# Reordered prologue loads, a one-read turn for the normalised input, and a rescheduled main loop with the second norm split from the feed-forward

A Trainium2 kernel in Tile, reviewed for correctness before it was run.

## The reference

~~~python
import numpy as np
import jax
import jax.numpy as jnp
def _softmax(x, axis=-1):
    return jax.nn.softmax(x, axis=axis)
def _gelu(x):
    return jax.nn.gelu(x, approximate=True)
def _silu(x):
    return jax.nn.silu(x)
def _sigmoid(x):
    return jax.nn.sigmoid(x)
def _layernorm(x, axis=-1, eps=1e-05):
    m = jnp.mean(x, axis=axis, keepdims=True)
    v = jnp.var(x, axis=axis, keepdims=True)
    return (x - m) / jnp.sqrt(v + eps)
def _scatter_add(tgt, idx, src, axis=0):
    return tgt.at[idx].add(src)
def _segment_sum(src, seg, n):
    return jax.ops.segment_sum(src, seg, n)
kernel_name = 'mk_seq_preln_d1_jaxref_r2_288565'
def setup_inputs(seed: int=0):
    np.random.seed(seed)
    _w = jnp.asarray
    def _L0_attn_setup():
        import jax, jax.numpy as jnp
        import numpy as np
        D_MODEL = 512
        N_HEADS = 16
        D_HEAD = D_MODEL // N_HEADS
        EPS = 1e-05
        def _forward(x, ln_g, ln_b, W_qkv, b_qkv, W_gate, b_gate, W_proj, b_proj):
            B, T, D = x.shape
            H, d = (N_HEADS, D_HEAD)
            mu = jnp.mean(x, axis=-1, keepdims=True)
            var = jnp.mean((x - mu) ** 2, axis=-1, keepdims=True)
            x_norm = (x - mu) * jax.lax.rsqrt(var + EPS) * ln_g + ln_b
            qkv = x_norm @ W_qkv + b_qkv
            q, k, v = jnp.split(qkv, 3, axis=-1)
            gate = jax.nn.sigmoid(x @ W_gate + b_gate)
            gate = gate / (jnp.mean(gate, axis=-1, keepdims=True) + EPS)
            q = (q * gate).reshape(B, T, H, d)
            k = (k * gate).reshape(B, T, H, d)
            v = v.reshape(B, T, H, d)
            q = jax.nn.relu(q.astype(jnp.float32)) ** 2 + EPS
            k = jax.nn.relu(k.astype(jnp.float32)) ** 2 + EPS
            v = v.astype(jnp.float32)
            qT = jnp.transpose(q, (1, 0, 2, 3))
            kT = jnp.transpose(k, (1, 0, 2, 3))
            vT = jnp.transpose(v, (1, 0, 2, 3))
            def step(carry, inp):
                kv_s, k_s = carry
                q_t, k_t, v_t = inp
                kv_s = kv_s + k_t[..., :, None] * v_t[..., None, :]
                k_s = k_s + k_t
                num = jnp.einsum('bhd,bhdm->bhm', q_t, kv_s)
                den = jnp.einsum('bhd,bhd->bh', q_t, k_s)[..., None] + EPS
                return ((kv_s, k_s), num / den)
            init = (jnp.zeros((B, H, d, d), jnp.float32), jnp.zeros((B, H, d), jnp.float32))
            _, outT = jax.lax.scan(step, init, (qT, kT, vT))
            out = jnp.transpose(outT, (1, 0, 2, 3)).astype(x.dtype).reshape(B, T, D)
            return out @ W_proj + b_proj
        key = jax.random.key(seed)
        ks = jax.random.split(key, 7)
        B, T = (4, 1024)
        s = 1.0 / np.sqrt(D_MODEL)
        return {'x': jax.random.normal(ks[0], (B, T, D_MODEL), dtype=jnp.float32), 'ln_g': jnp.ones((D_MODEL,), jnp.float32), 'ln_b': jnp.zeros((D_MODEL,), jnp.float32), 'W_qkv': jax.random.normal(ks[1], (D_MODEL, 3 * D_MODEL), jnp.float32) * s, 'b_qkv': jnp.zeros((3 * D_MODEL,), jnp.float32), 'W_gate': jax.random.normal(ks[2], (D_MODEL, D_MODEL), jnp.float32) * s, 'b_gate': jnp.zeros((D_MODEL,), jnp.float32), 'W_proj': jax.random.normal(ks[3], (D_MODEL, D_MODEL), jnp.float32) * s, 'b_proj': jnp.zeros((D_MODEL,), jnp.float32)}
    _L0_attn_in = _L0_attn_setup()
    def _L0_ffn_setup():
        import jax, jax.numpy as jnp
        import numpy as np
        D_MODEL, D_FF, RANK = (512, 2048, 128)
        B, S = (4, 2048)
        key = jax.random.key(seed)
        ks = jax.random.split(key, 7)
        return {'x': jax.random.normal(ks[0], (B, S, D_MODEL), dtype=jnp.float32), 'U1': jax.random.normal(ks[1], (D_MODEL, RANK), dtype=jnp.float32) * 0.02, 'V1': jax.random.normal(ks[2], (RANK, D_FF), dtype=jnp.float32) * 0.02, 'b1': jnp.zeros((D_FF,), dtype=jnp.float32), 'U2': jax.random.normal(ks[3], (D_FF, RANK), dtype=jnp.float32) * 0.02, 'V2': jax.random.normal(ks[4], (RANK, D_MODEL), dtype=jnp.float32) * 0.02, 'b2': jnp.zeros((D_MODEL,), dtype=jnp.float32)}
    _L0_ffn_in = _L0_ffn_setup()
    _d = {'L0_attn_x': _L0_attn_in['x'], 'L0_attn_ln_g': _L0_attn_in['ln_g'], 'L0_attn_ln_b': _L0_attn_in['ln_b'], 'L0_attn_W_qkv': _L0_attn_in['W_qkv'], 'L0_attn_b_qkv': _L0_attn_in['b_qkv'], 'L0_attn_W_gate': _L0_attn_in['W_gate'], 'L0_attn_b_gate': _L0_attn_in['b_gate'], 'L0_attn_W_proj': _L0_attn_in['W_proj'], 'L0_attn_b_proj': _L0_attn_in['b_proj'], 'L0_ffn_U1': _L0_ffn_in['U1'], 'L0_ffn_V1': _L0_ffn_in['V1'], 'L0_ffn_b1': _L0_ffn_in['b1'], 'L0_ffn_U2': _L0_ffn_in['U2'], 'L0_ffn_V2': _L0_ffn_in['V2'], 'L0_ffn_b2': _L0_ffn_in['b2']}
    _x0 = _d['L0_attn_x']
    _d['L0_attn_x'] = jax.random.normal(jax.random.fold_in(jax.random.key(seed), 1), (4, 2048, 512), dtype=_x0.dtype)
    del _x0
    return _d
def reference(L0_attn_x, L0_attn_ln_g, L0_attn_ln_b, L0_attn_W_qkv, L0_attn_b_qkv, L0_attn_W_gate, L0_attn_b_gate, L0_attn_W_proj, L0_attn_b_proj, L0_ffn_U1, L0_ffn_V1, L0_ffn_b1, L0_ffn_U2, L0_ffn_V2, L0_ffn_b2):
    def _L0_attn_ref(x, ln_g, ln_b, W_qkv, b_qkv, W_gate, b_gate, W_proj, b_proj):
        import jax, jax.numpy as jnp
        import numpy as np
        D_MODEL = 512
        N_HEADS = 16
        D_HEAD = D_MODEL // N_HEADS
        EPS = 1e-05
        def _forward(x, ln_g, ln_b, W_qkv, b_qkv, W_gate, b_gate, W_proj, b_proj):
            B, T, D = x.shape
            H, d = (N_HEADS, D_HEAD)
            mu = jnp.mean(x, axis=-1, keepdims=True)
            var = jnp.mean((x - mu) ** 2, axis=-1, keepdims=True)
            x_norm = (x - mu) * jax.lax.rsqrt(var + EPS) * ln_g + ln_b
            qkv = x_norm @ W_qkv + b_qkv
            q, k, v = jnp.split(qkv, 3, axis=-1)
            gate = jax.nn.sigmoid(x @ W_gate + b_gate)
            gate = gate / (jnp.mean(gate, axis=-1, keepdims=True) + EPS)
            q = (q * gate).reshape(B, T, H, d)
            k = (k * gate).reshape(B, T, H, d)
            v = v.reshape(B, T, H, d)
            q = jax.nn.relu(q.astype(jnp.float32)) ** 2 + EPS
            k = jax.nn.relu(k.astype(jnp.float32)) ** 2 + EPS
            v = v.astype(jnp.float32)
            qT = jnp.transpose(q, (1, 0, 2, 3))
            kT = jnp.transpose(k, (1, 0, 2, 3))
            vT = jnp.transpose(v, (1, 0, 2, 3))
            def step(carry, inp):
                kv_s, k_s = carry
                q_t, k_t, v_t = inp
                kv_s = kv_s + k_t[..., :, None] * v_t[..., None, :]
                k_s = k_s + k_t
                num = jnp.einsum('bhd,bhdm->bhm', q_t, kv_s)
                den = jnp.einsum('bhd,bhd->bh', q_t, k_s)[..., None] + EPS
                return ((kv_s, k_s), num / den)
            init = (jnp.zeros((B, H, d, d), jnp.float32), jnp.zeros((B, H, d), jnp.float32))
            _, outT = jax.lax.scan(step, init, (qT, kT, vT))
            out = jnp.transpose(outT, (1, 0, 2, 3)).astype(x.dtype).reshape(B, T, D)
            return out @ W_proj + b_proj
        return _forward(x, ln_g, ln_b, W_qkv, b_qkv, W_gate, b_gate, W_proj, b_proj)
    def _L0_ffn_ref(x, U1, V1, b1, U2, V2, b2):
        import jax, jax.numpy as jnp
        import numpy as np
        D_MODEL, D_FF, RANK = (512, 2048, 128)
        B, S = (4, 2048)
        P = jnp.einsum('bsd,dr->bsr', x, U1)
        H = jax.nn.gelu(jnp.einsum('bsr,rf->bsf', P, V1) + b1)
        Q = jnp.einsum('bsf,fr->bsr', H, U2)
        return jnp.einsum('bsr,rd->bsd', Q, V2) + b2
    x = L0_attn_x
    x = x + _L0_attn_ref(_layernorm(x, axis=-1), L0_attn_ln_g, L0_attn_ln_b, L0_attn_W_qkv, L0_attn_b_qkv, L0_attn_W_gate, L0_attn_b_gate, L0_attn_W_proj, L0_attn_b_proj)
    x = x + _L0_ffn_ref(_layernorm(x, axis=-1), L0_ffn_U1, L0_ffn_V1, L0_ffn_b1, L0_ffn_U2, L0_ffn_V2, L0_ffn_b2)
    return x
_drawn_inputs = setup_inputs
def setup_inputs(seed=0):
    import zlib
    import numpy as np
    out = dict(_drawn_inputs(seed))
    spreads = {'L0_attn_ln_g': (1.0, 0.2),
     'L0_attn_ln_b': (0.0, 0.1),
     'L0_attn_b_qkv': (0.0, 0.1),
     'L0_attn_b_gate': (0.0, 0.8),
     'L0_attn_b_proj': (0.0, 0.1),
     'L0_ffn_b1': (0.0, 0.8),
     'L0_ffn_b2': (0.0, 0.594)}
    factors = {'L0_ffn_U1': 5.451, 'L0_ffn_V1': 5.467, 'L0_ffn_U2': 3.935, 'L0_ffn_V2': 4.232}
    for name, (base, spread) in spreads.items():
        noise = np.random.default_rng([zlib.crc32(name.encode()), seed]).standard_normal(out[name].shape)
        drawn = base * np.exp(spread * noise) if base else spread * noise
        out[name] = jnp.asarray(drawn.astype(out[name].dtype))
    for name, factor in factors.items():
        out[name] = (out[name] * factor).astype(out[name].dtype)
    return out
~~~

## The kernel before

This version passed the check below.

~~~python
from contextlib import ExitStack
import concourse.bass as bass
import concourse.tile as tile
from concourse import mybir
from concourse._compat import with_exitstack
from concourse.masks import make_identity, make_upper_triangular
F32 = mybir.dt.float32
AF = mybir.ActivationFunctionType
ALU = mybir.AluOpType
AX = mybir.AxisListType
P = 128
EPS = 1e-5
@with_exitstack
def tile_linear_attention_block(
    ctx: ExitStack,
    tc: tile.TileContext,
    x: bass.AP,
    ln_g: bass.AP,
    ln_b: bass.AP,
    w_qkv: bass.AP,
    b_qkv: bass.AP,
    w_gate: bass.AP,
    b_gate: bass.AP,
    w_proj: bass.AP,
    b_proj: bass.AP,
    u1: bass.AP,
    v1: bass.AP,
    b1: bass.AP,
    u2: bass.AP,
    v2: bass.AP,
    b2: bass.AP,
    out: bass.AP,
):
    nc = tc.nc
    B, T, D = x.shape
    DH = 32
    H = D // DH
    NK = D // P
    HG = P // DH
    FF = v1.shape[1]
    NF = FF // P
    R = u1.shape[1]
    NJ = 4
    BT = NJ * P
    NC = B * T // P
    NBLK = NC // NJ
    SEQ = T // P
    assert D == 512 and R == P and T % BT == 0
    xf = x.flatten_outer_dims()
    of = out.flatten_outer_dims()
    const = ctx.enter_context(tc.tile_pool(name="const", bufs=1))
    xp = ctx.enter_context(tc.tile_pool(name="xp", bufs=17))
    work = ctx.enter_context(tc.tile_pool(name="work", bufs=1))
    psum = ctx.enter_context(tc.tile_pool(name="psum", bufs=1, space=bass.MemoryType.PSUM))
    dram = ctx.enter_context(tc.tile_pool(name="dram", bufs=1, space=bass.MemoryType.DRAM))
    def bank(name):
        return psum.tile([P, 512], F32, tag="bank", bufs=6, name=name)
    x_of = {}
    def load_x(c):
        t = xp.tile([P, D], F32, tag="x", name=f"x_{c}")
        nc.sync.dma_start(t, xf[bass.ts(c, P), :])
        x_of[c] = t
    def columns(src, n, name):
        t = const.tile([P, n], F32, tag=name, name=name)
        nc.scalar.dma_start(t, src.rearrange("(k p) -> p k", p=P))
        return t
    def weights(src, name, cols=1):
        k, n = src.shape[0] // P, src.shape[1]
        t = const.tile([P, k, n], F32, tag=name, name=name)
        step = max(1, k // 4)
        pieces = []
        for m in range(cols):
            at = slice(m * n // cols, (m + 1) * n // cols)
            for c in range(0, k, step):
                pieces.append(
                    lambda c=c, at=at: nc.sync.dma_start(
                        t[:, c : c + step, at],
                        src[c * P : (c + step) * P, at].rearrange("(k p) n -> p k n", p=P),
                    )
                )
        return t, pieces
    def load(pieces):
        for piece in pieces:
            piece()
    load_x(0)
    g_col = columns(ln_g, NK, "g_col")
    b_col = columns(ln_b, NK, "b_col")
    def row(src, tag, bufs, name):
        t = work.tile([1, D], F32, tag=tag, bufs=bufs, name=name)
        nc.scalar.dma_start(t, src.unsqueeze(0))
        return t
    bg_one = row(b_gate, "a", 4, "bg_one")
    bqkv_one = [row(b_qkv[bass.ts(n, D)], "a", 4, f"bqkv_one_{n}") for n in range(3)]
    bp_one = row(b_proj, "oT", 1, "bp_one")
    b2_one = row(b2, "pT", 1, "b2_one")
    b1_col = columns(b1, NF, "b1_col")
    wg, pieces = weights(w_gate, "wg")
    load(pieces)
    for c in range(1, NJ):
        load_x(c)
    wqkv, pieces = weights(w_qkv, "wqkv", cols=3)
    load(pieces)
    load_x(NJ)
    wp, pieces = weights(w_proj, "wp")
    load(pieces)
    for c in range(NJ + 1, NJ + 2):
        load_x(c)
    u1_sb, pieces = weights(u1, "u1_sb")
    load(pieces)
    v1_sb, pieces = weights(v1, "v1_sb")
    load(pieces)
    u2_sb, pieces = weights(u2, "u2_sb")
    load(pieces)
    v2_sb, pieces = weights(v2, "v2_sb")
    load(pieces)
    ident = const.tile([P, P], F32, tag="ident", name="ident")
    make_identity(nc, ident)
    causal = const.tile([P, P], F32, tag="causal", name="causal")
    make_upper_triangular(nc, causal, val=1.0, diag=True)
    own_head = const.tile([P, P], F32, tag="own_head", name="own_head")
    nc.gpsimd.memset(own_head, 0.0)
    for r in range(HG):
        nc.gpsimd.memset(own_head[r * DH : (r + 1) * DH, r * DH : (r + 1) * DH], 1.0)
    keep = const.tile([P, NK, P + 1], F32, tag="keep", name="keep")
    nc.gpsimd.memset(keep, 1.0)
    nc.gpsimd.memset(keep[:, :, 0:1], 0.0)
    eps_col = const.tile([P, 1], F32, tag="eps_col", name="eps_col")
    nc.gpsimd.memset(eps_col, EPS)
    def new_moments(name):
        return work.tile([P, NJ, nc.vector.BN_AGGR_DIM], F32, tag="mv", bufs=5, name=name)
    def moments(src, mv, j):
        st = work.tile([P, nc.vector.BN_STATS_DIM], F32, tag="st", bufs=4, name="st")
        nc.vector.bn_stats(st, src)
        nc.vector.bn_aggr(mv[:, j, :], st)
    def inverse_deviation(var, tag, name):
        n = var.shape[-1]
        sd = work.tile([P, NJ], F32, tag="sd", bufs=4, name=f"sd_{name}")
        nc.scalar.activation(sd[:, 0:n], var, AF.Sqrt, bias=eps_col)
        rs = work.tile([P, NJ], F32, tag=tag, bufs=5, name=f"{tag}_{name}")
        nc.vector.reciprocal(rs[:, 0:n], sd[:, 0:n])
        return rs[:, 0:n]
    def normalizer(mean, rs, name):
        n = rs.shape[-1]
        shift = work.tile([P, NJ], F32, tag="shift", bufs=6, name=f"shift_{name}")
        nc.vector.scalar_tensor_tensor(shift[:, 0:n], mean, -1.0, rs, ALU.mult, ALU.mult)
        return rs, shift
    def normalized(src, norm, j, name):
        t = work.tile([P, D], F32, tag="xn", bufs=2, name=name)
        rs, shift = norm
        nc.scalar.activation(
            t, src, AF.Identity, scale=rs[:, j : j + 1], bias=shift[:, j : j + 1]
        )
        return t
    def features_first(src, name):
        ps = bank(name)
        for k in range(NK):
            nc.tensor.transpose(ps[:, bass.ts(k, P)], src[:, bass.ts(k, P)], ident)
        return ps.rearrange("p (g t) -> p g t", t=P)
    NQ = P // DH
    def turned(src, to, name, order="k t"):
        st = work.tile([P, NQ, P], F32, tag="blocks", bufs=3, name=f"blocks_{name}")
        nc.vector.transpose(
            st.rearrange(f"p j ({order}) -> p k j t", t=DH),
            src.rearrange("p (k j m) -> p k j m", k=NK, m=DH),
        )
        dr = dram.tile([P, NQ, P], F32, tag="dr", bufs=6, name=f"dr_{name}")
        nc.sync.dma_start(dr, st)
        for i in range(NQ):
            nc.sync.dma_start(
                to[:, i].rearrange("p a b -> p (a b)"),
                dr[i * DH : (i + 1) * DH].rearrange("m j f -> j m f"),
            )
    first_norm = {}
    def first_norm_factors(chunks, mv):
        at = slice(chunks[0] % NJ, chunks[-1] % NJ + 1)
        name = str(chunks[0])
        rs = inverse_deviation(mv[:, at, 1], "rs_o", name)
        norm = normalizer(mv[:, at, 0], rs, f"o{name}")
        inner = work.tile([P, NJ], F32, tag="inner", bufs=2, name=f"inner_{name}")
        inner = inner[:, 0 : len(chunks)]
        nc.vector.tensor_tensor(inner, mv[:, at, 1], rs, ALU.mult)
        nc.vector.tensor_tensor(inner, inner, rs, ALU.mult)
        scale = inverse_deviation(inner, "scale", name)
        for n, c in enumerate(chunks):
            first_norm[c] = norm, n, scale[:, n : n + 1]
    xlT_of = {}
    def normalize_chunk(c):
        norm, n, _ = first_norm[c]
        xl = normalized(x_of[c], norm, n, f"xl_{c}")
        t = work.tile([P, NQ, DH, NK], F32, tag="xlT", bufs=NJ, name=f"xlT_{c}")
        xlT_of[c] = t
        if c < NJ:
            ps = features_first(xl, f"ps_xl_{c}")
            nc.scalar.copy(
                t.rearrange("p i t k -> p k (i t)"), ps
            )
        else:
            turned(xl, t, f"xl_{c}", "t k")
    def project(c, w, col, name):
        ps = bank(name)
        for k in range(NK):
            nc.tensor.matmul(
                ps,
                xlT_of[c][:, :, :, k].rearrange("p i t -> p (i t)"),
                w[:, k, col : col + D],
                start=(k == 0),
                stop=(k == NK - 1),
            )
        return ps
    def temp(name):
        return work.tile([P, D], F32, tag="tmp", bufs=2, name=name)
    def gate_of(c):
        ps = project(c, wg, 0, f"ps_g_{c}")
        gate = work.tile([P, D], F32, tag="gate", bufs=NJ, name=f"gate_{c}")
        nc.vector.tensor_add(gate, ps, bg_row)
        total = work.tile([P, 1], F32, tag="total", bufs=NJ, name=f"total_{c}")
        nc.scalar.activation(gate, gate, AF.Sigmoid, accum_out=total)
        rg = work.tile([P, 1], F32, tag="rg", bufs=NJ, name=f"rg_{c}")
        return gate, total, rg
    def gate_factor(total, rg):
        nc.vector.tensor_scalar(rg, total, 1.0 / D, EPS, ALU.mult, ALU.add)
        nc.vector.reciprocal(rg, rg)
    def squares_of(c, n, gate, rg):
        ps = project(c, wqkv, n * D, f"ps_qk_{c}_{n}")
        t = temp(f"qk_{c}_{n}")
        nc.vector.scalar_tensor_tensor(
            t, ps, first_norm[c][2], bqkv_row[:, n * D : (n + 1) * D], ALU.mult, ALU.add
        )
        nc.vector.scalar_tensor_tensor(t, t, 0.0, gate, ALU.max, ALU.mult)
        sq = work.tile([P, D], F32, tag="qk"[n], bufs=2, name=f"{'qk'[n]}_{c}")
        nc.scalar.activation(sq, t, AF.Square, scale=rg)
        return sq
    def values_of(c):
        scale = first_norm[c][2]
        ps = project(c, wqkv, 2 * D, f"ps_v_{c}")
        v = work.tile([P, D], F32, tag="v", bufs=2, name=f"v_{c}")
        nc.vector.scalar_tensor_tensor(
            v, ps, scale, bqkv_row[:, 2 * D : 3 * D], ALU.mult, ALU.add
        )
        return v
    state = {"S": None, "sums": None, "bank": None}
    def turn_queries(c, q):
        nc.scalar.activation(q, q, AF.Identity, bias=eps_col)
        qT = work.tile([P, NQ, NK, DH], F32, tag="qT", bufs=2, name=f"qT_{c}")
        turned(q, qT, f"q_{c}")
        return qT
    def turn_keys(c, k):
        t = work.tile([P, NQ, NK, DH], F32, tag="kq", name=f"kq_{c}")
        turned(k, t, f"k_{c}")
        nc.gpsimd.tensor_scalar_add(k, k, EPS)
        return t
    def sums_of(c, kq, qT):
        kT = work.tile([P, NK, P + 1], F32, tag="kT", bufs=2, name=f"kT_{c}")
        if c % SEQ == 0:
            nc.gpsimd.memset(kT[:, :, 0:1], 0.0)
        else:
            nc.gpsimd.tensor_copy(kT[:, :, 0:1], state["sums"][:, :, P : P + 1])
        nc.scalar.activation(
            kT[:, :, 1 : P + 1].rearrange("p k (i t) -> p k i t", t=DH),
            kq.rearrange("p i k t -> p k i t"),
            AF.Identity,
            bias=eps_col,
        )
        sums = work.tile([P, NK, P + 1], F32, tag="sums", bufs=2, name=f"sums_{c}")
        flat = "p g t -> p (g t)"
        nc.vector.tensor_tensor_scan(
            sums.rearrange(flat),
            keep.rearrange(flat),
            kT.rearrange(flat),
            0.0,
            ALU.mult,
            ALU.add,
        )
        state["sums"] = sums
        qs = work.tile([P, NK, P], F32, tag="qsum", name=f"qsum_{c}")
        nc.gpsimd.tensor_mul(
            qs.rearrange("p k (i t) -> p k i t", t=DH),
            qT.rearrange("p i k t -> p k i t"),
            sums[:, :, 1 : P + 1].rearrange("p k (i t) -> p k i t", t=DH),
        )
        return kT, qs
    def scores_of(c, qT, kT):
        ps = [bank(f"ps_a_{c}_{r}") for r in range(HG)]
        for g in range(NK):
            for r in range(HG):
                rows = slice(r * DH, (r + 1) * DH)
                nc.tensor.matmul(
                    ps[r][:, bass.ts(g, P)],
                    kT[rows, g, 1 : P + 1],
                    qT[rows, :, g, :],
                    start=True,
                    stop=True,
                )
        scores = []
        for r in range(HG):
            a = work.tile([P, NK, P], F32, tag="a", bufs=4, name=f"a_{c}_{r}")
            nc.vector.tensor_tensor(
                a,
                ps[r].rearrange("p (g t) -> p g t", t=P),
                causal.unsqueeze(1).to_broadcast([P, NK, P]),
                ALU.mult,
            )
            scores.append(a)
        return scores
    def inverse_denominators(c, qs):
        back = work.tile([P, H, DH], F32, tag="back", name=f"back_{c}")
        nc.vector.transpose(back.rearrange("p n d -> p (n d)"), qs.rearrange("p g t -> p (g t)"))
        den = work.tile([P, H], F32, tag="den", bufs=2, name=f"den_{c}")
        nc.vector.reduce_sum(den, back, axis=AX.X)
        nc.vector.tensor_scalar_add(den, den, EPS)
        nc.vector.reciprocal(den, den)
        inv = work.tile([P, NK, P], F32, tag="inv", bufs=2, name=f"inv_{c}")
        nc.vector.transpose(
            inv.rearrange("p g t -> p (g t)"), den.unsqueeze(2).to_broadcast([P, H, DH])
        )
        return inv
    def weighted(c, scores, qT, k, v, inv):
        S = state["S"]
        first = c % SEQ == 0
        num = bank(f"ps_n_{c}")
        if not first:
            for g in range(NK):
                nc.tensor.matmul(
                    num[:, bass.ts(g, P)],
                    S[:, g, :],
                    qT[:, :, g, :],
                    start=(g == 0),
                    stop=False,
                    skip_group_check=True,
                )
        for g in range(NK):
            for r in range(HG):
                h = g * HG + r
                nc.tensor.matmul(
                    num[r * DH : (r + 1) * DH, bass.ts(g, P)],
                    v[:, h * DH : (h + 1) * DH],
                    scores[r][:, g, :],
                    start=first and g == 0,
                    stop=True,
                    skip_group_check=True,
                )
        oT = work.tile([P, NK, P], F32, tag="oT", name=f"oT_{c}")
        nc.vector.tensor_tensor(oT, num.rearrange("p (g t) -> p g t", t=P), inv, ALU.mult)
        if c % SEQ != SEQ - 1:
            if first:
                state["bank"] = psum.tile([P, 512], F32, tag="S", name=f"ps_S_{c}")
            for g in range(NK):
                nc.tensor.matmul(
                    state["bank"][:, bass.ts(g, P)],
                    k[:, bass.ts(g, P)],
                    v[:, bass.ts(g, P)],
                    start=first and g == 0,
                    stop=True,
                    skip_group_check=True,
                )
            new = work.tile([P, NK, P], F32, tag="S", bufs=2, name=f"S_{c}")
            nc.vector.tensor_tensor(
                new,
                state["bank"].rearrange("p (g e) -> p g e", e=P),
                own_head.unsqueeze(1).to_broadcast([P, NK, P]),
                ALU.mult,
            )
            state["S"] = new
        return oT
    def project_out(c, oT, mv):
        ps = bank(f"ps_p_{c}")
        for g in range(NK):
            nc.tensor.matmul(ps, oT[:, g, :], wp[:, g, :], start=(g == 0), stop=(g == NK - 1))
        xt = x_of[c]
        nc.vector.tensor_add(xt, ps, xt)
        moments(xt, mv, c % NJ)
    def feed_forward(b, mv):
        rs = inverse_deviation(mv[:, :, 1], "rs_f", str(b))
        norm = normalizer(mv[:, :, 0], rs, f"f{b}")
        held = {"h": {}}
        x2T = work.tile([P, NJ, NQ, NK, DH], F32, tag="x2T", name=f"x2T_{b}")
        def normalize(j):
            xt = x_of[b * NJ + j]
            x2 = normalized(xt, norm, j, f"x2_{b}_{j}")
            nc.gpsimd.tensor_add(xt, xt, b2_row)
            turned(x2, x2T[:, j], f"x2_{b}_{j}")
        def down():
            ps = bank(f"ps_P_{b}")
            for k in range(NK):
                nc.tensor.matmul(
                    ps,
                    u1_sb[:, k, :],
                    x2T[:, :, :, k, :].rearrange("p j i t -> p (j i) t"),
                    start=(k == 0),
                    stop=(k == NK - 1),
                )
            held["p"] = work.tile([P, BT], F32, tag="pT", name=f"pT_{b}")
            nc.vector.tensor_copy(held["p"], ps)
            held["q"] = psum.tile([P, BT], F32, tag="acc", name=f"ps_Q_{b}")
        def hidden(f):
            ps = bank(f"ps_h_{b}_{f}")
            nc.tensor.matmul(ps, v1_sb[:, 0, bass.ts(f, P)], held["p"], start=True, stop=True)
            h = work.tile([P, BT], F32, tag="h", bufs=3, name=f"h_{b}_{f}")
            nc.scalar.activation(h, ps, AF.Gelu_apprx_tanh, bias=b1_col[:, f : f + 1])
            held["h"][f] = h
        def gather(f):
            nc.tensor.matmul(
                held["q"], u2_sb[:, f, :], held["h"].pop(f), start=(f == 0), stop=(f == NF - 1)
            )
        def both(f):
            if f < NF:
                hidden(f)
            if f >= 2:
                gather(f - 2)
            if f == NF + 1:
                held["qs"] = work.tile([P, BT], F32, tag="qs", name=f"qs_{b}")
                nc.vector.tensor_copy(held["qs"], held["q"])
        def up(j):
            c = b * NJ + j
            ps = bank(f"ps_u_{c}")
            nc.tensor.matmul(ps, held["qs"][:, bass.ts(j, P)], v2_sb[:, 0, :], start=True, stop=True)
            xt = x_of.pop(c)
            nc.vector.tensor_add(xt, ps, xt)
            nc.sync.dma_start(of[bass.ts(c, P), :], xt)
        return [lambda j=j: normalize(j) for j in range(NJ)], (
            [down]
            + [lambda f=f: both(f) for f in range(NF + 2)]
            + [lambda j=j: up(j) for j in range(NJ)]
        )
    rest = []
    def pump(n):
        for _ in range(min(n, len(rest))):
            rest.pop(0)()
    ones = const.tile([1, P], F32, tag="ones", name="ones")
    nc.gpsimd.memset(ones, 1.0)
    wide = work.tile([P, NK, P], F32, tag="qs", name="wide")
    nc.vector.tensor_copy(wide, b_col.unsqueeze(2).to_broadcast([P, NK, P]))
    bg_row = const.tile([P, D], F32, tag="bg_row", name="bg_row")
    bqkv_row = const.tile([P, 3 * D], F32, tag="bqkv_row", name="bqkv_row")
    bp_row = const.tile([P, D], F32, tag="bp_row", name="bp_row")
    b2_row = const.tile([P, D], F32, tag="b2_row", name="b2_row")
    def spread(to, one, name):
        ps = bank(name)
        nc.tensor.matmul(ps, ones, one, start=True, stop=True)
        nc.vector.tensor_copy(to, ps)
    def fold_norm(n):
        cols = slice(n * D, (n + 1) * D)
        ps = bank(f"ps_b_{n}")
        nc.tensor.matmul(ps, ones, bqkv_one[n], start=True, stop=False)
        for k in range(NK):
            nc.tensor.matmul(ps, wide[:, k, :], wqkv[:, k, cols], start=False, stop=(k == NK - 1))
        nc.vector.tensor_copy(bqkv_row[:, cols], ps)
        for k in range(NK):
            nc.vector.tensor_scalar_mul(wqkv[:, k, cols], wqkv[:, k, cols], g_col[:, k : k + 1])
    mv = new_moments("mv_0")
    gates = {}
    spread(bg_row, bg_one, "ps_bg")
    for c in range(NJ):
        moments(x_of[c], mv, c)
        first_norm_factors([c], mv)
        normalize_chunk(c)
        gates[c] = gate_of(c)
    mv_first = new_moments("mv_1")
    moments(x_of[NJ], mv_first, 0)
    for c in range(NJ):
        gate_factor(*gates[c][1:])
    for n in range(3):
        fold_norm(n)
    spread(bp_row, bp_one, "ps_bp")
    spread(b2_row, b2_one, "ps_b2")
    mv_second = None
    ready = None
    waiting = []
    for c in range(NC + 1):
        b, j = divmod(c, NJ)
        live = c < NC
        def spare():
            if waiting:
                waiting.pop(0)()
        if live:
            gate, total, rg = gates[c] if c in gates else gate_of(c)
            if NJ <= c + 1 < NC:
                normalize_chunk(c + 1)
        if ready is not None:
            q_, k_, v_, qT, kT, qs = ready
            scores = scores_of(c - 1, qT, kT)
            inv = inverse_denominators(c - 1, qs)
        if live:
            if c not in gates:
                gate_factor(total, rg)
            q = squares_of(c, 0, gate, rg)
        if c > NJ and j == 2:
            rest += ahead
        pump(1)
        if ready is not None:
            oT = weighted(c - 1, scores, qT, k_, v_, inv)
        if live:
            qT = turn_queries(c, q)
            k = squares_of(c, 1, gate, rg)
            spare()
        else:
            pump(2)
        if ready is not None:
            if (c - 1) % NJ == 0:
                mv_second = new_moments(f"mv2_{b}")
            nc.gpsimd.tensor_add(x_of[c - 1], x_of[c - 1], bp_row)
            project_out(c - 1, oT, mv_second)
        if live:
            kq = turn_keys(c, k)
            spare()
            v = values_of(c)
            n = c + NJ + 1
            if n < NC:
                if n % NJ == 0:
                    mv_first = new_moments(f"mv_{n // NJ}")
                moments(x_of[n], mv_first, n % NJ)
                if n % NJ == NJ - 1:
                    first_norm_factors(range(n + 1 - NJ, n + 1), mv_first)
            if c + 6 < NC:
                load_x(c + 6)
        pump(3)
        spare()
        pump(2)
        if live:
            kT, qs = sums_of(c, kq, qT)
            ready = q, k, v, qT, kT, qs
        if c >= NJ and j == 0:
            waiting, ahead = feed_forward(b - 1, mv_second)
            spare()
    while waiting:
        waiting.pop(0)()
    rest += ahead
    pump(len(rest))
_INS = [
    "L0_attn_x",
    "L0_attn_ln_g",
    "L0_attn_ln_b",
    "L0_attn_W_qkv",
    "L0_attn_b_qkv",
    "L0_attn_W_gate",
    "L0_attn_b_gate",
    "L0_attn_W_proj",
    "L0_attn_b_proj",
    "L0_ffn_U1",
    "L0_ffn_V1",
    "L0_ffn_b1",
    "L0_ffn_U2",
    "L0_ffn_V2",
    "L0_ffn_b2",
]
_OUTS = [((4, 2048, 512), "float32")]
def kernel(**inputs):
    import numpy as _np
    import concourse.bacc as _bacc
    import concourse.tile as _tile
    from concourse import mybir as _mybir
    from concourse.bass_utils import run_bass_kernel_spmd as _run
    nc = _bacc.Bacc("TRN2", target_bir_lowering=False, num_devices=1)
    arrays, args = {}, []
    for name in _INS:
        a = _np.ascontiguousarray(inputs[name])
        arrays[f"in_{name}_dram"] = a
        args.append(
            nc.dram_tensor(
                f"in_{name}_dram", a.shape, _mybir.dt.from_np(a.dtype), kind="ExternalInput"
            ).ap()
        )
    for i, (shape, dtype) in enumerate(_OUTS):
        dt = _mybir.dt.from_np(_np.dtype(dtype))
        args.append(nc.dram_tensor(f"out_{i}_dram", shape, dt, kind="ExternalOutput").ap())
    with _tile.TileContext(nc) as tc:
        tile_linear_attention_block(tc, *args)
    r = _run(nc, [arrays], core_ids=[0])
    got = tuple(r.results[0][f"out_{i}_dram"] for i in range(len(_OUTS)))
    return got[0]
~~~

## The change

The change shortens the start and the tail and evens out the steady state. Bias rows and columns move to the queue and position where they are first needed, and an early Sqrt warms the activation table. The normalised input is turned through a DRAM tile that is gathered by one wide read, so the projections get a contiguous stationary operand. Queries and keys of a chunk are made before the previous chunk's scores. The second layer norm becomes `second_norm`, done per block in general and chunk by chunk in the last block, with a TensorE transpose for the final chunk so the tail is short.

~~~diff
--- before.py
+++ after.py
@@ -59,11 +59,11 @@
     def load_x(c):
         t = xp.tile([P, D], F32, tag="x", name=f"x_{c}")
         nc.sync.dma_start(t, xf[bass.ts(c, P), :])
         x_of[c] = t
-    def columns(src, n, name):
+    def columns(src, n, name, queue):
         t = const.tile([P, n], F32, tag=name, name=name)
-        nc.scalar.dma_start(t, src.rearrange("(k p) -> p k", p=P))
+        queue.dma_start(t, src.rearrange("(k p) -> p k", p=P))
         return t
     def weights(src, name, cols=1):
         k, n = src.shape[0] // P, src.shape[1]
         t = const.tile([P, k, n], F32, tag=name, name=name)
@@ -81,31 +81,31 @@
         return t, pieces
     def load(pieces):
         for piece in pieces:
             piece()
+    def row(src, tag, bufs, name, queue):
+        t = work.tile([1, D], F32, tag=tag, bufs=bufs, name=name)
+        queue.dma_start(t, src.unsqueeze(0))
+        return t
     load_x(0)
-    g_col = columns(ln_g, NK, "g_col")
-    b_col = columns(ln_b, NK, "b_col")
-    def row(src, tag, bufs, name):
-        t = work.tile([1, D], F32, tag=tag, bufs=bufs, name=name)
-        nc.scalar.dma_start(t, src.unsqueeze(0))
-        return t
-    bg_one = row(b_gate, "a", 4, "bg_one")
-    bqkv_one = [row(b_qkv[bass.ts(n, D)], "a", 4, f"bqkv_one_{n}") for n in range(3)]
-    bp_one = row(b_proj, "oT", 1, "bp_one")
-    b2_one = row(b2, "pT", 1, "b2_one")
-    b1_col = columns(b1, NF, "b1_col")
+    bg_one = row(b_gate, "a", 4, "bg_one", nc.scalar)
+    b_col = columns(ln_b, NK, "b_col", nc.scalar)
+    g_col = columns(ln_g, NK, "g_col", nc.scalar)
     wg, pieces = weights(w_gate, "wg")
     load(pieces)
     for c in range(1, NJ):
         load_x(c)
     wqkv, pieces = weights(w_qkv, "wqkv", cols=3)
-    load(pieces)
+    load(pieces[:NK])
+    bqkv_one = [row(b_qkv[bass.ts(n, D)], "a", 4, f"bqkv_one_{n}", nc.sync) for n in range(3)]
+    load(pieces[NK:])
     load_x(NJ)
     wp, pieces = weights(w_proj, "wp")
     load(pieces)
-    for c in range(NJ + 1, NJ + 2):
-        load_x(c)
+    load_x(NJ + 1)
+    bp_one = row(b_proj, "oT", 1, "bp_one", nc.sync)
+    b2_one = row(b2, "pT", 1, "b2_one", nc.sync)
+    b1_col = columns(b1, NF, "b1_col", nc.sync)
     u1_sb, pieces = weights(u1, "u1_sb")
     load(pieces)
     v1_sb, pieces = weights(v1, "v1_sb")
     load(pieces)
@@ -125,8 +125,10 @@
     nc.gpsimd.memset(keep, 1.0)
     nc.gpsimd.memset(keep[:, :, 0:1], 0.0)
     eps_col = const.tile([P, 1], F32, tag="eps_col", name="eps_col")
     nc.gpsimd.memset(eps_col, EPS)
+    first_root = const.tile([P, 1], F32, tag="first_root", name="first_root")
+    nc.scalar.activation(first_root, eps_col, AF.Sqrt)
     def new_moments(name):
         return work.tile([P, NJ, nc.vector.BN_AGGR_DIM], F32, tag="mv", bufs=5, name=name)
     def moments(src, mv, j):
         st = work.tile([P, nc.vector.BN_STATS_DIM], F32, tag="st", bufs=4, name="st")
@@ -156,21 +158,34 @@
         for k in range(NK):
             nc.tensor.transpose(ps[:, bass.ts(k, P)], src[:, bass.ts(k, P)], ident)
         return ps.rearrange("p (g t) -> p g t", t=P)
     NQ = P // DH
-    def turned(src, to, name, order="k t"):
-        st = work.tile([P, NQ, P], F32, tag="blocks", bufs=3, name=f"blocks_{name}")
+    def blocks(src, name):
+        st = work.tile([P, NQ, NK, DH], F32, tag="blocks", bufs=3, name=f"blocks_{name}")
         nc.vector.transpose(
-            st.rearrange(f"p j ({order}) -> p k j t", t=DH),
-            src.rearrange("p (k j m) -> p k j m", k=NK, m=DH),
-        )
+            st.rearrange("p j k t -> p k j t"), src.rearrange("p (k j m) -> p k j m", k=NK, m=DH)
+        )
+        return st
+    def turned_in_quarters(src, to, name):
+        st = blocks(src, name)
         dr = dram.tile([P, NQ, P], F32, tag="dr", bufs=6, name=f"dr_{name}")
-        nc.sync.dma_start(dr, st)
+        nc.sync.dma_start(dr, st.rearrange("p j k t -> p j (k t)"))
         for i in range(NQ):
             nc.sync.dma_start(
-                to[:, i].rearrange("p a b -> p (a b)"),
+                to[:, i].rearrange("p k t -> p (k t)"),
                 dr[i * DH : (i + 1) * DH].rearrange("m j f -> j m f"),
             )
+    def turned(src, to, name):
+        st = blocks(src, name)
+        dr = dram.tile([DH, NQ, NK, NQ, DH], F32, tag="drn", bufs=2, name=f"drn_{name}")
+        for i in range(NQ):
+            nc.sync.dma_start(
+                dr[:, :, :, i, :].rearrange("m j k t -> m (j k) t"),
+                st[i * DH : (i + 1) * DH].rearrange("m j k t -> m (j k) t"),
+            )
+        nc.sync.dma_start(
+            to.rearrange("p k t -> p (k t)"), dr.rearrange("m j k i t -> j m (k i t)")
+        )
     first_norm = {}
     def first_norm_factors(chunks, mv):
         at = slice(chunks[0] % NJ, chunks[-1] % NJ + 1)
         name = str(chunks[0])
@@ -186,23 +201,20 @@
     xlT_of = {}
     def normalize_chunk(c):
         norm, n, _ = first_norm[c]
         xl = normalized(x_of[c], norm, n, f"xl_{c}")
-        t = work.tile([P, NQ, DH, NK], F32, tag="xlT", bufs=NJ, name=f"xlT_{c}")
+        t = work.tile([P, NK, P], F32, tag="xlT", bufs=NJ, name=f"xlT_{c}")
         xlT_of[c] = t
         if c < NJ:
-            ps = features_first(xl, f"ps_xl_{c}")
-            nc.scalar.copy(
-                t.rearrange("p i t k -> p k (i t)"), ps
-            )
+            nc.scalar.copy(t, features_first(xl, f"ps_xl_{c}"))
         else:
-            turned(xl, t, f"xl_{c}", "t k")
+            turned(xl, t, f"xl_{c}")
     def project(c, w, col, name):
         ps = bank(name)
         for k in range(NK):
             nc.tensor.matmul(
                 ps,
-                xlT_of[c][:, :, :, k].rearrange("p i t -> p (i t)"),
+                xlT_of[c][:, k, :],
                 w[:, k, col : col + D],
                 start=(k == 0),
                 stop=(k == NK - 1),
             )
@@ -241,13 +253,13 @@
     state = {"S": None, "sums": None, "bank": None}
     def turn_queries(c, q):
         nc.scalar.activation(q, q, AF.Identity, bias=eps_col)
         qT = work.tile([P, NQ, NK, DH], F32, tag="qT", bufs=2, name=f"qT_{c}")
-        turned(q, qT, f"q_{c}")
+        turned_in_quarters(q, qT, f"q_{c}")
         return qT
     def turn_keys(c, k):
         t = work.tile([P, NQ, NK, DH], F32, tag="kq", name=f"kq_{c}")
-        turned(k, t, f"k_{c}")
+        turned_in_quarters(k, t, f"k_{c}")
         nc.gpsimd.tensor_scalar_add(k, k, EPS)
         return t
     def sums_of(c, kq, qT):
         kT = work.tile([P, NK, P + 1], F32, tag="kT", bufs=2, name=f"kT_{c}")
@@ -368,18 +380,28 @@
             nc.tensor.matmul(ps, oT[:, g, :], wp[:, g, :], start=(g == 0), stop=(g == NK - 1))
         xt = x_of[c]
         nc.vector.tensor_add(xt, ps, xt)
         moments(xt, mv, c % NJ)
-    def feed_forward(b, mv):
-        rs = inverse_deviation(mv[:, :, 1], "rs_f", str(b))
-        norm = normalizer(mv[:, :, 0], rs, f"f{b}")
+    def second_norm(b, chunks, mv, x2T):
+        at = slice(chunks[0] % NJ, chunks[-1] % NJ + 1)
+        name = str(chunks[0])
+        rs = inverse_deviation(mv[:, at, 1], "rs_f", name)
+        norm = normalizer(mv[:, at, 0], rs, f"f{name}")
+        def normalize(n, c):
+            xt = x_of[c]
+            x2 = normalized(xt, norm, n, f"x2_{c}")
+            nc.gpsimd.tensor_add(xt, xt, b2_row)
+            to = x2T[:, c % NJ]
+            if c == NC - 1:
+                nc.scalar.copy(
+                    to.rearrange("p i k t -> p k i t"),
+                    features_first(x2, f"ps_x2_{c}").rearrange("p k (i t) -> p k i t", t=DH),
+                )
+            else:
+                turned_in_quarters(x2, to, f"x2_{c}")
+        return [lambda n=n, c=c: normalize(n, c) for n, c in enumerate(chunks)]
+    def feed_forward(b, x2T):
         held = {"h": {}}
-        x2T = work.tile([P, NJ, NQ, NK, DH], F32, tag="x2T", name=f"x2T_{b}")
-        def normalize(j):
-            xt = x_of[b * NJ + j]
-            x2 = normalized(xt, norm, j, f"x2_{b}_{j}")
-            nc.gpsimd.tensor_add(xt, xt, b2_row)
-            turned(x2, x2T[:, j], f"x2_{b}_{j}")
         def down():
             ps = bank(f"ps_P_{b}")
             for k in range(NK):
                 nc.tensor.matmul(
@@ -416,9 +438,9 @@
             nc.tensor.matmul(ps, held["qs"][:, bass.ts(j, P)], v2_sb[:, 0, :], start=True, stop=True)
             xt = x_of.pop(c)
             nc.vector.tensor_add(xt, ps, xt)
             nc.sync.dma_start(of[bass.ts(c, P), :], xt)
-        return [lambda j=j: normalize(j) for j in range(NJ)], (
+        return (
             [down]
             + [lambda f=f: both(f) for f in range(NF + 2)]
             + [lambda j=j: up(j) for j in range(NJ)]
         )
@@ -448,62 +470,51 @@
         for k in range(NK):
             nc.vector.tensor_scalar_mul(wqkv[:, k, cols], wqkv[:, k, cols], g_col[:, k : k + 1])
     mv = new_moments("mv_0")
     gates = {}
-    spread(bg_row, bg_one, "ps_bg")
-    for c in range(NJ):
-        moments(x_of[c], mv, c)
-        first_norm_factors([c], mv)
-        normalize_chunk(c)
-        gates[c] = gate_of(c)
-    mv_first = new_moments("mv_1")
-    moments(x_of[NJ], mv_first, 0)
+    for c in range(NJ + 1):
+        if c < NJ:
+            moments(x_of[c], mv, c)
+            first_norm_factors([c], mv)
+            normalize_chunk(c)
+        if c == 0:
+            spread(bg_row, bg_one, "ps_bg")
+        else:
+            gates[c - 1] = gate_of(c - 1)
     for c in range(NJ):
         gate_factor(*gates[c][1:])
     for n in range(3):
         fold_norm(n)
-    spread(bp_row, bp_one, "ps_bp")
-    spread(b2_row, b2_one, "ps_b2")
-    mv_second = None
+    mv_first = new_moments("mv_1")
+    moments(x_of[NJ], mv_first, 0)
+    mv_second = x2T = None
     ready = None
     waiting = []
+    def spare():
+        if waiting:
+            waiting.pop(0)()
     for c in range(NC + 1):
         b, j = divmod(c, NJ)
         live = c < NC
-        def spare():
-            if waiting:
-                waiting.pop(0)()
         if live:
             gate, total, rg = gates[c] if c in gates else gate_of(c)
             if NJ <= c + 1 < NC:
                 normalize_chunk(c + 1)
+            spare()
+            if c not in gates:
+                gate_factor(total, rg)
+            q = squares_of(c, 0, gate, rg)
+            spare()
+            k = squares_of(c, 1, gate, rg)
+            q_turned = turn_queries(c, q)
         if ready is not None:
             q_, k_, v_, qT, kT, qs = ready
             scores = scores_of(c - 1, qT, kT)
             inv = inverse_denominators(c - 1, qs)
-        if live:
-            if c not in gates:
-                gate_factor(total, rg)
-            q = squares_of(c, 0, gate, rg)
-        if c > NJ and j == 2:
-            rest += ahead
-        pump(1)
-        if ready is not None:
-            oT = weighted(c - 1, scores, qT, k_, v_, inv)
-        if live:
-            qT = turn_queries(c, q)
-            k = squares_of(c, 1, gate, rg)
-            spare()
-        else:
-            pump(2)
-        if ready is not None:
-            if (c - 1) % NJ == 0:
-                mv_second = new_moments(f"mv2_{b}")
-            nc.gpsimd.tensor_add(x_of[c - 1], x_of[c - 1], bp_row)
-            project_out(c - 1, oT, mv_second)
+        pump(1 if live else 3)
+        spare()
         if live:
             kq = turn_keys(c, k)
-            spare()
             v = values_of(c)
             n = c + NJ + 1
             if n < NC:
                 if n % NJ == 0:
@@ -512,20 +523,38 @@
                 if n % NJ == NJ - 1:
                     first_norm_factors(range(n + 1 - NJ, n + 1), mv_first)
             if c + 6 < NC:
                 load_x(c + 6)
-        pump(3)
+        if c == 0:
+            spread(bp_row, bp_one, "ps_bp")
+            spread(b2_row, b2_one, "ps_b2")
+        if ready is not None:
+            e = c - 1
+            if e % NJ == 0:
+                mv_second = new_moments(f"mv2_{e // NJ}")
+            nc.gpsimd.tensor_add(x_of[e], x_of[e], bp_row)
+            oT = weighted(e, scores, qT, k_, v_, inv)
+            if not live:
+                pump(1)
+            project_out(e, oT, mv_second)
+            last = e // NJ == NBLK - 1
+            if e % NJ == (0 if last else NJ - 1):
+                x2T = work.tile([P, NJ, NQ, NK, DH], F32, tag="x2T", name=f"x2T_{e // NJ}")
+            if last:
+                waiting += second_norm(e // NJ, [e], mv_second, x2T)
+            elif e % NJ == NJ - 1:
+                waiting = second_norm(e // NJ, range(e + 1 - NJ, e + 1), mv_second, x2T)
+        if live:
+            kT, qs = sums_of(c, kq, q_turned)
+            ready = q, k, v, q_turned, kT, qs
         spare()
-        pump(2)
-        if live:
-            kT, qs = sums_of(c, kq, qT)
-            ready = q, k, v, qT, kT, qs
-        if c >= NJ and j == 0:
-            waiting, ahead = feed_forward(b - 1, mv_second)
-            spare()
-    while waiting:
-        waiting.pop(0)()
-    rest += ahead
+        if j == 1 and c > NJ:
+            pump(3)
+            rest += feed_forward(b - 1, x2T)
+            pump(3)
+        else:
+            pump((5, 6, 4, 4)[j])
+    rest += feed_forward(NBLK - 1, x2T)
     pump(len(rest))
 _INS = [
     "L0_attn_x",
     "L0_attn_ln_g",
~~~

## The check

The check is the build for the chip, then a run in the instruction-level simulator with its race detector on. The run must end, and the outputs must be finite and agree with the reference within bounds. The ways it can end:

A. it passes
B. a data race: two accesses to the same memory (SBUF, PSUM or DRAM) that nothing orders, a PSUM bank conflict among them
C. a semaphore race: a wait that different increments can meet, or an increment or clear that is not ordered with a wait and can change what the wait sees
D. deadlock or hang: instructions wait on each other for ever, whether the build finds the cycle, the simulator stops, or the run times out
E. NaN or inf turns up in an output or on the way
F. wrong values: finite, but they differ from the reference by more than the check allows
G. a read of memory that was never written or still holds another tile's data, or an access out of bounds
H. the build refuses the kernel: no space, an operand or instruction that the hardware rules do not allow, or a check of the builder such as low-precision accumulation
I. the chip stops the program with an error

## The review, before the run

Sizes: `NC` = 64, `NJ` = 4, `NBLK` = 16, and the loop runs c = 0..64.

**x2T handover (least trusted).** `x2T` is one Python variable. It is rebound under `if e % NJ == (0 if last else NJ - 1):` and read later in the same trip by `rest += feed_forward(b - 1, x2T)`.
- Normal block: at c = 4, e = 3 binds x2T_0, and the trailing `spare()` writes quarter 0. At c = 5 three spares write the other quarters. Then j == 1 appends `feed_forward(0, x2T_0)`, and `down` reads a full tile. This holds through c = 57.
- c = 60: e = 59 binds x2T_14, and chunk 56 is normalised.
- c = 61: three spares write chunks 57 to 59 into x2T_14. Then e = 60 and `last` is true (60 // 4 = 15). Since e % 4 == 0, `x2T` is rebound to x2T_15. The closing `spare()` normalises chunk 60 into x2T_15[:, 0].
- Still c = 61: j == 1, so `feed_forward(14, x2T)` receives x2T_15, not x2T_14. `pump(3)` runs `down` at once.
- `down` reads `x2T[:, :, :, k, :]`, all four j. Only j = 0 of x2T_15 has a writer so far. Quarters 1 to 3 get theirs from trips 62, 63 and 64.
- The tag has one slot. x2T_14 is released after its own writes, because nothing reads it, and x2T_15 takes the same bytes. Quarters 1 to 3 therefore still hold x2T_14's data, and the matmul reads bytes its tile never wrote. The simulator refuses that read. If it did not, block 14's first chunk would get chunk 60's activations.
- There is no cycle: `down` waits only for quarter 0, and the later writes wait for `down`. The slot change and the quarter-0 dependency order the old writes before the read, so this is not a race.

**New `turned`.** st[32i+m, j, k, t] = src[32i+t, 128k+32j+m]. The four writes fill dr[m, j, k, i, t], and the read `m j k i t -> j m (k i t)` gives to[p, k, token]. `(j k)` merges at stride 128. The read overlaps all four writes, so Tile orders it. Safe.

**Last-chunk transpose.** `p k (i t) -> p k i t` into `p i k t -> p k i t` agrees with the quarter layout. Safe.

**Pump counts.** One feed-forward has 1 + 18 + 4 = 23 steps. One block of trips pumps 4 + 5 + 6 + 4 + 4 = 23, so `acc`, `pT` and `qs` (one slot each) never overlap. Safe.

**Slots.**
- `x`: 15 live of 17.
- `k`, `v`, `qT`: two live of two, because c's are written before c-1's are consumed.
- `kq`, `qsum`, `oT`: the last read precedes the next write.
- `a`: `bg_one` and `bqkv_one` are read before a_0.
- `oT`, `pT` rows: `spread` at c == 0 reads `bp_one` and `b2_one` before oT_0 and pT_0.
- `h`: three of three.
- `xlT`: four of four in the prologue.

**PSUM.** 6 + 1 + 1 = 8 banks. `scores_of` needs four `bank` tiles at once, and the tag has six slots. Safe.

**SBUF.** With tiles padded to 32 bytes, the count is about 212,832 bytes per partition, `first_root` included. The Trainium skill's SBUF page leaves about 208 KiB (212,992) after the descriptor scratch. It is tight but appears to fit.

**Prologue.** `bg_row` is spread before `gate_of(0)`. `fold_norm` follows all gates and precedes `squares_of`. `mv_1` gets chunk 4 before chunks 5 to 7. Safe.

**Semaphores and numerics.** Tile generates every wait. The arithmetic is unchanged apart from the transpose path.

Chances: A 4%, B 2%, C 1%, D 3%, E 2%, F 6%, G 78%, H 3%, I 1%.

Forecast: G.

## The result

The version read memory that it had not written, or went out of bounds.

~~~text
RuntimeError: Attempt to read data for sbuf tensor x2T_15_12348 (id: 2459) accessed memory that's potentially conflicting with
  - x2T_14_12121 (line 541, id: 2414)
~~~

## The repair

A later version passed the same check. Against the failing version:

~~~diff
--- before.py
+++ after.py
@@ -486,7 +486,8 @@
         fold_norm(n)
     mv_first = new_moments("mv_1")
     moments(x_of[NJ], mv_first, 0)
-    mv_second = x2T = None
+    mv_second = None
+    x2T_of = {}
     ready = None
     waiting = []
     def spare():
@@ -538,22 +539,26 @@
             project_out(e, oT, mv_second)
             last = e // NJ == NBLK - 1
             if e % NJ == (0 if last else NJ - 1):
-                x2T = work.tile([P, NJ, NQ, NK, DH], F32, tag="x2T", name=f"x2T_{e // NJ}")
-            if last:
-                waiting += second_norm(e // NJ, [e], mv_second, x2T)
-            elif e % NJ == NJ - 1:
-                waiting = second_norm(e // NJ, range(e + 1 - NJ, e + 1), mv_second, x2T)
+                x2T_of[e // NJ] = work.tile(
+                    [P, NJ, NQ, NK, DH], F32, tag="x2T", name=f"x2T_{e // NJ}"
+                )
+            if last or e % NJ == NJ - 1:
+                chunks = [e] if last else range(e + 1 - NJ, e + 1)
+                waiting += second_norm(e // NJ, chunks, mv_second, x2T_of[e // NJ])
         if live:
             kT, qs = sums_of(c, kq, q_turned)
             ready = q, k, v, q_turned, kT, qs
-        spare()
+        if not live:
+            while waiting:
+                spare()
         if j == 1 and c > NJ:
             pump(3)
-            rest += feed_forward(b - 1, x2T)
+            rest += feed_forward(b - 1, x2T_of.pop(b - 1))
             pump(3)
         else:
             pump((5, 6, 4, 4)[j])
-    rest += feed_forward(NBLK - 1, x2T)
+        spare()
+    rest += feed_forward(NBLK - 1, x2T_of.pop(NBLK - 1))
     pump(len(rest))
 _INS = [
     "L0_attn_x",
~~~

## Which parts matter

Each of these was run through the same check:

- only the part of the repair at lines 489 to 489 (from `mv_second = x2T = None`) of the failing version: read memory that it had not written, or went out of bounds, as before

## Why

The fault is one Python name that already holds the next block's tile at the moment it is read for the block before. The rebinding is under `if e % NJ == (0 if last else NJ - 1):`. The read comes later in the same trip, at `rest += feed_forward(b - 1, x2T)`.

For blocks 0 to 14 the name is rebound at e % 4 == 3, in trip c = 4b + 4 of block b. The read is one trip later, at j == 1, and for blocks 0 to 13 nothing rebinds the name in between. For the last block the rebinding is brought forward to its first chunk, so it falls into the trip in which block 14 is handed over.

The count at the end is as follows.
- At c = 60, e = 59 binds x2T_14. The closing `spare()` normalises chunk 56 into it.
- At c = 61 three `spare()` calls normalise chunks 57 to 59 into x2T_14. Then e = 60 gives `last` = (60 // 4 == 15), which is true, and 60 % 4 == 0. The name now holds x2T_15.
- The closing `spare()` of that trip normalises chunk 60 into x2T_15[:, 0].
- Since j == 1, `feed_forward(14, x2T_15)` is appended. The earlier block's 23 steps are used up by the first `pump(3)`, so the second `pump(3)` starts with `down`.
- `down` reads `x2T[:, :, :, k, :]`, all four quarters. Quarters 1 to 3 of x2T_15 are written only in trips 62 to 64.

The tag x2T has one slot and nothing reads x2T_14, so x2T_14 is free once its own writes are done. x2T_15 takes the same bytes, and three quarters of them still belong to x2T_14. The tool names exactly this pair: a read of `x2T_15_12348` that conflicts with `x2T_14_12121 (line 541, id: 2414)`. Line 541 is the `work.tile` line. The message does not name the reading instruction, but `down` is the only reader of such a tile. The `down` of block 15 runs after all four quarters are written.

In the repair, by reading, the dictionary does the essential work. `x2T_of[e // NJ] = work.tile(` and `x2T_of.pop(b - 1)` key each tile by its block, so block 14 receives x2T_14 although x2T_15 already exists. This is a cure and not a silenced check: the right tile is read, and the later version also agrees with the reference.

The closing `spare()` moved below the pumps belongs with it. With one slot, the first write of x2T_15 must wait until `down` of block 14 has read x2T_14. At the old place that write stood in the code before `down`; at the new place it stands after. By reading, the move alone would not cure the fault, since the single name would still pass x2T_15 (not run). Whether the dictionary with the old `spare()` place would pass is not settled (not run).

The part at line 489 was run alone and failed as before. It replaces only the initial `None`, and the name is bound at e = 3 before its first use. The rest looks unrelated:
- `waiting +=` in place of `waiting =` changes nothing, because the list is empty when a normal block fills it.
- `while waiting: spare()` at c = 64 has one entry to run, which a single `spare()` also ran. It only keeps chunk 63 ahead of that trip's last pump, where it stood before the closing `spare()` was moved.

## On a chip

It would do harm: by the code, block 14's feed-forward would read chunk 60's activations in place of chunk 56's, so 128 output rows would be finite but wrong. Quarters 1 to 3 would come out right by luck, because the one slot still holds chunks 57 to 59 in the same layout. This rests on reading the code; no chip run is shown.

## The review in hindsight

The review was right in cause and letter. The deciding step was to treat `x2T` as one rebindable variable and follow it through the last block on its own: "Since e % 4 == 0, `x2T` is rebound to x2T_15", in the same trip in which "`feed_forward(14, x2T)` receives x2T_15, not x2T_14".

It then counted which quarters had a writer when `down` ran, and used the single slot to say whose bytes the other three held. The tool's message names the same two tiles in the same roles.

It also gave reasons for ruling out a deadlock and a race. `down` waits only for quarter 0, and the slot change orders the old writes before the read. That separated G from B and D. No real flaw shows in the steps that bear on the result.

## What to carry to other kernels

When a change makes the last block of a loop follow a different schedule, trace the trips where the normal schedule and the special one overlap, with real trip numbers. A variable that is rebound on one condition and consumed by a later step on another is safe only if no rebinding can fall between a tile's creation and its use; key such tiles by block instead. For a tag with one slot, also check that the last read of the old tile stands in the code before the first write of the new one. Agreement over all the regular blocks says nothing about the last two.
